# A change to a kernel

A Trainium2 kernel in raw Bass. Each change is traced through the code before it is run; then its result is given, and at the end why.

## The inputs

From the reference program:

~~~python
kernel_name = 'mk_adaln_d2_jaxref_r8_57b593'
~~~

The reference program's inputs, by name, type and shape:

~~~text
L0_attn_hidden_states: float32 [4, 256, 256]
L0_attn_W_qkvz: float32 [256, 12288]
L0_attn_W_ba: float32 [256, 64]
L0_attn_conv_w: float32 [8192, 4]
L0_attn_dt_bias: float32 [32]
L0_attn_A_log: float32 [32]
L0_attn_norm_weight: float32 [128]
L0_attn_W_out: float32 [4096, 256]
L0_ffn_wq_gate: int32 [704, 256]
L0_ffn_s_gate: float32 [704]
L0_ffn_wq_up: int32 [704, 256]
L0_ffn_s_up: float32 [704]
L0_ffn_wq_down: int32 [256, 704]
L0_ffn_s_down: float32 [256]
L0_c: float32 [4, 256]
L0_wmod: float32 [256, 1536]
L1_attn_wq: float32 [256, 256]
L1_attn_wk: float32 [256, 256]
L1_attn_wv: float32 [256, 256]
L1_attn_wo: float32 [256, 256]
L1_ffn_factors: float32 [8, 256, 256]
L1_ffn_bias: float32 [256]
L1_c: float32 [4, 256]
L1_wmod: float32 [256, 1536]
~~~

## The kernel

This version passes the check below. Parts that the changes do not touch are left out, as marked.

~~~python
import concourse.bass as bass
from concourse import mybir
from contextlib import ExitStack
import numpy as np
F32 = mybir.dt.float32
BF16 = mybir.dt.bfloat16
F32R = mybir.dt.float32r
I32 = mybir.dt.int32
ALU = mybir.AluOpType
ACT = mybir.ActivationFunctionType
AX = mybir.AxisListType
B, T, D = 4, 256, 256
P = 128
NC = T // P
NT = B * NC
KC = D // P
NKH, R = 16, 2
NVH = NKH * R
DK = 128
CW = 2 * DK + 2 * R * DK
# ... lines 21 to 26 stand in the diff
HREM = HID - (HT - 1) * P
NH1, HD = 16, 16
RANK = 8
MODS = 6
def build(nc, x_d, wqkvz_d, wba_d, convw_d, dtb_d, alog_d, nw_d, wout_d, wg_d, sg_d, wu_d, su_d, wd_d, sd_d,
# ... lines 32 to 34 left out
    def sem(name):
        if name not in sems:
            sems[name] = outer.enter_context(nc.semaphore(name))
        return sems[name]
    def wait(eng, name, value):
        if isinstance(value, int) and value <= 0:
            return
        eng.wait_ge(sem(name), value)
# ... lines 43 to 49 left out
    with outer:
        def sb(name, shape, dt=F32, ctx=outer):
            return ctx.enter_context(nc.sbuf_tensor(name, shape, dt))
# ... lines 53 to 60 stand in the diff
        hT = sb("hT", [P, KC, B * T])
        eye = sb("eye", [P, T])
# ... lines 63 to 67 left out
        mhalf = sb("mhalf", [P, NT])
# ... lines 69 to 96 left out
        def ln_scalar(act, i, layer, shift, scale):
            for b in range(B):
                act.wait_ge(sem("ln_tr"), i * B + b + 1)
                for k in range(KC):
                    nc.scalar.activation(hT[:, k, b * T:(b + 1) * T], bank[b % 2][:, k * T:(k + 1) * T],
                                         ACT.Identity, bias=modT[:, layer, shift * KC + k, b:b + 1],
                                         scale=modT[:, layer, scale * KC + k, b:b + 1]).then_inc(sem("ln_hT"), 1)
# ... lines 104 to 109 left out
        with ExitStack() as s0:
# ... lines 111 to 165 left out
            def _(dve):
# ... lines 167 to 170 left out
                for l in range(2):
                    dve.wait_ge(sem("mod_tr"), l + 1)
                    half = MODS * KC * B // 2
# ... lines 174 to 198 left out
                src = mrow[:].rearrange("b l (g n) -> b (l g) n", g=2)[:, :, 2 * D:3 * D]
# ... lines 200 to 241 left out
        acc = xn
        with ExitStack() as s1:
            rqk = sb("rqk", [P, KC, 2 * DK], ctx=s1)
            rvz = sb("rvz", [P, KC, 2 * R * DK], ctx=s1)
            wqk = [[sb(f"wqk_{part}{p}", [P, KC, 2 * DK], F32R, ctx=s1) for part in ("hi", "lo")] for p in range(2)]
            wvz = [[sb(f"wvz_{part}{p}", [P, KC, 2 * R * DK], F32R, ctx=s1) for part in ("hi", "lo")] for p in range(2)]
            wo = [sb(f"wo{p}", [P, R, D], ctx=s1) for p in range(2)]
            alb = [sb("alb0", [P, R, B * T], ctx=s1)[:], x[:].rearrange("p t d -> p (t d)").rearrange("p (r n) -> p r n", r=R)]
# ... lines 250 to 268 stand in the diff
            Dm = sb("Dm", [SLOTS, BLK, BLK], ctx=s1)
# ... lines 270 to 292 stand in the diff
            LEAD_QK, LEAD_GRAM, LEAD_VZ = 2 * B, 2 * B - 1, 3
            NG = NKH * B
# ... lines 295 to 307 left out
                        wait(nc.tensor, "bp", at(kh, b, 4))
# ... lines 309 to 318 left out
                wait(nc.tensor, "bp", at(kh, b, 4))
# ... lines 320 to 328 left out
                last.then_inc(sem("gram"), 1)
# ... lines 330 to 349 left out
            def pe_vt(kh, p, b):
# ... lines 351 to 353 left out
                for c in range(NC):
                    for h in range(R):
                        n = c * R + h
                        last = nc.tensor.transpose(bVT[:, n * P:(n + 1) * P], sv[b % 2][:, h, c * P:(c + 1) * P], ident)
                last.then_inc(sem("vt"), 1)
# ... lines 359 to 405 stand in the diff
                    o = bO[:, (c * R + h) * P:(c * R + h + 1) * P]
                    last = nc.tensor.matmul(o, block_of(p, b, h, 0, 0, c), Y[:, 0, h, :], start=True, stop=(c == 0))
                    if c == 1:
                        last = nc.tensor.matmul(o, block_of(p, b, h, 0, 1, 1), Y[:, 1, h, :], start=False, stop=True)
                last.then_inc(sem("o"), 1)
            def pe_ot(kh, p, b):
                wait(nc.tensor, "ogn", at(kh, b, 4, 4))
                v = at(kh, b, 2, 8)
                wait(nc.tensor, "vs", min(v, 2 * NG) if isinstance(v, int) else v)
                for h in range(R):
                    for c in range(NC):
                        n = h * NC + c
                        last = nc.tensor.transpose(bOT[:, n * P:(n + 1) * P], ogn[:, c, h, :], ident)
                last.then_inc(sem("ot"), 1)
# ... lines 420 to 427 stand in the diff
                    last = nc.tensor.matmul(bF[:, c * D:(c + 1) * D], OTs[:, h, c, :], wo[p][:, h, :],
# ... lines 429 to 431 left out
            def beside(kh, p, b, n):
                k2, b2 = shift(kh, b, n)
# ... lines 434 to 473 stand in the diff
                wait(nc.scalar, "silu_" + name, at(kh, b, 1))
                for t in range(2):
                    nc.scalar.activation(dst[:, t, :], bk[:, t * T:(t + 1) * T], ACT.Copy,
                                         scale=cw[p][:, first + t, TAPS - 1:TAPS]).then_inc(sem("tap0_" + name), 1)
            def act_silu_qk(kh, p, b):
                wait(nc.scalar, "conv_qk", at(kh, b, 6, 6))
                wait(nc.scalar, "gram", at(kh, b, 1, -1))
# ... lines 481 to 483 left out
                nc.scalar.activation(sqq[b % 2][:], sqk[b % 2][:], ACT.Square).then_inc(sem("square_qk"), 1)
            def act_silu_z(kh, p, b):
                wait(nc.scalar, "z_mm", at(kh, b, 1, 1))
                nc.scalar.activation(zs[:, b].rearrange("p c n -> p (c n)"), bZ[:], ACT.Silu).then_inc(sem("silu_z"), 1)
            def act_silu_v(kh, p, b):
                wait(nc.scalar, "conv_v", at(kh, b, 6, 6))
                wait(nc.scalar, "vt", at(kh, b, 1, -1))
# ... lines 491 to 522 stand in the diff
                nc.scalar.activation(wqk[p][0][:], rqk[:], ACT.Copy).then_inc(sem("wqk_high"), 1)
            def act_split_vz(kh, p):
                wait(nc.scalar, f"vz_in{p}", (kh - p) * 16 + 32)
                wait(nc.scalar, "z_mm", at(kh - 1, 0, 1))
                nc.scalar.activation(wvz[p][0][:], rvz[:], ACT.Copy).then_inc(sem("wvz_high"), 1)
            def act_turn(kh):
                wait(nc.scalar, "t_step", (kh + 1) * NTS)
                wait(nc.scalar, "t_out1", kh * 32)
                nc.scalar.activation(Tt[:], Tn[:].rearrange("s j i -> s i j"), ACT.Copy).then_inc(sem("t_turned"), 1)
            def act_ots(kh, p, b):
                wait(nc.scalar, "ot", at(kh, b, 1, 1))
                wait(nc.scalar, "f", at(kh, b, 1))
                nc.scalar.activation(OTs[:].rearrange("p h c t -> p (h c t)"), bOT[:], ACT.Copy).then_inc(sem("ots"), 1)
            def act_step(kh, p, b):
# ... lines 537 to 562 stand in the diff
                        wait(nc.vector, "tap0_" + name, at(kh, b, 2, 2))
                    else:
                        wait(nc.vector, "conv_" + name, at(kh, b, 6, 2 * (s - 2) + t + 1))
                    nc.vector.scalar_tensor_tensor(dst[:, t, s:T], bk[:, t * T:(t + 1) * T - s],
                                                   cw[p][:, first + t, TAPS - 1 - s:TAPS - s], dst[:, t, s:T],
                                                   ALU.mult, ALU.add).then_inc(sem("conv_" + name), 1)
# ... lines 569 to 582 left out
            def dve_split_vz(kh, p):
                wait(nc.vector, "wvz_high", kh + 1)
                nc.vector.tensor_tensor(wvz[p][1][:], rvz[:], wvz[p][0][:].bitcast(F32), ALU.subtract).then_inc(sem("wvz_split"), 1)
# ... lines 586 to 590 left out
            def dve_bet(kh, p):
                src = beta[:, :, kh * R:kh * R + R] if isinstance(kh, int) else beta[:, :, bass.ds(kh * R, R)]
# ... lines 593 to 606 stand in the diff
                                        ALU.mult).then_inc(sem("cj"), 1)
            def dve_bp(kh, p, b, h, g1=bG1):
# ... lines 609 to 612 left out
                nc.vector.scalar_tensor_tensor(BP[p][:, b, h, :, 0:T], g1[:].rearrange("p (x t) -> p x t", x=2), cj[i][:, 0, h:h + 1],
# ... lines 614 to 642 stand in the diff
                wait(nc.vector, "acc", at(kh, b, 1, 1 - B))
                nc.vector.tensor_tensor(a, a, bF[:], ALU.add).then_inc(sem("acc"), 1)
            def dve_step(kh, p, b):
                qk, gram, vz, last = (beside(kh, p, b, n) for n in (LEAD_QK, LEAD_GRAM, LEAD_VZ, -1))
                def taps_qk(n):
                    if qk:
                        dve_tap(*qk, "qk", bQK, cqk, 0, n)
                def taps_v(n):
                    if vz:
# ... lines 652 to 699 stand in the diff
            def pool_inverse_start(kh):
                wait(nc.gpsimd, "t_out0", kh * 32)
                wait(nc.gpsimd, "t_turned", kh)
                pool_step_done(nc.gpsimd.memset(Tn[:], 0.0), kh * NTS + 1)
# ... lines 704 to 711 stand in the diff
                    pool_step_done(nc.gpsimd.tensor_tensor(t, Dm[:, j, j + 1:BLK].unsqueeze(2).broadcast_to([SLOTS, r, c]),
                                                           Tn[:, j, 0:c].unsqueeze(1).broadcast_to([SLOTS, r, c]), ALU.mult),
                                   kh * NTS + 2 * j + 3)
# ... lines 715 to 727 stand in the diff
                    pool_inverse(kh + 1, *SPLIT[b])
            def sp_load_qk(kh):
                p = kh % 2
                wait(nc.sync, "wqk_split", kh)
                wait(nc.sync, "conv_qk", at(kh - 1, 0, 6))
                wait(nc.sync, "scan", at(kh - 1, 0, 4))
                nc.sync.dma_start(rqk[:], wqkvz_d[:, kh * CW:kh * CW + 2 * DK].rearrange("(k p) n -> p k n", p=P)).then_inc(sem(f"qk_in{p}"), 16)
                nc.sync.dma_start(cw[p][:, 0:2, :], convw_d[0:2 * NKH * P].rearrange("(x g p) s -> p x g s", x=2, p=P)[:, :, kh, :])\
                    .then_inc(sem(f"qk_in{p}"), 16)
                nc.sync.dma_start(alb[p].rearrange("p r t -> p (r t)"),
                                  alpha_dr[kh * R:(kh + 1) * R, :].rearrange("(o r) t -> o (r t)", o=1).broadcast_to([P, R * B * T]))\
                    .then_inc(sem(f"qk_in{p}"), 16)
            def sp_load_vz(kh):
# ... lines 741 to 743 left out
                nc.sync.dma_start(rvz[:], wqkvz_d[:, kh * CW + 2 * DK:(kh + 1) * CW].rearrange("(k p) n -> p k n", p=P)).then_inc(sem(f"vz_in{p}"), 16)
                nc.sync.dma_start(cw[p][:, 2:4, :], convw_d.rearrange("(g p) s -> p g s", p=P)[:, 2 * NKH + kh * R:2 * NKH + (kh + 1) * R, :])\
                    .then_inc(sem(f"vz_in{p}"), 16)
# ... lines 747 to 780 stand in the diff
                sp.dma_start(nw[:], nw_d.rearrange("(p o) -> p o", o=1)).then_inc(sem("nw_in"), 16)
                sp_load_qk(0)
                sp_load_vz(0)
                sp_load_qk(1)
# ... lines 785 to 798 stand in the diff
                    sp.dma_start(x[:, NC * b:NC * (b + 1), :], x_d[b].rearrange("(c p) d -> p c d", p=P)).then_inc(sem("x_in"), 16)
            LOOP = (1, NKH - 4)
            def steps(one, kh, p):
                for b in range(B):
                    one(kh, p, b)
            @block.tensor
            def _(pe):
                pe.wait_ge(sem("const1"), 1)
                for g in range(LEAD_QK):
# ... lines 808 to 814 left out
                    if 0 <= g - B < LEAD_VZ:
# ... lines 816 to 818 left out
                            pe_z(0, 0, b, c)
                        if b:
                            pe_vt(0, 0, b - 1)
                steps(pe_step, 0, 0)
                with pe.Fori(*LOOP, 2) as kh:
                    steps(pe_step, kh, 1)
                    steps(pe_step, kh + 1, 0)
                for kh in range(NKH - 3, NKH):
                    steps(pe_step, kh, kh % 2)
                pe_ot(NKH - 1, 1, B - 1)
                for c in range(NC):
                    pe_f(NKH - 1, 1, B - 1, c)
            @block.scalar
            def _(act):
# ... lines 833 to 846 left out
                        act_silu_v(0, 0, b)
                act_split_qk(2, 0)
                act_turn(0)
                steps(act_step, 0, 0)
                with act.Fori(*LOOP, 2) as kh:
                    steps(act_step, kh, 1)
                    steps(act_step, kh + 1, 0)
                for kh in range(NKH - 3, NKH):
                    steps(act_step, kh, kh % 2)
                act_ss(NKH - 1, 1, B - 1)
                act_ogn(NKH - 1, 1, B - 1)
                act_ots(NKH - 1, 1, B - 1)
            @block.vector
# ... lines 860 to 865 stand in the diff
                    kh, b = divmod(g, B)
# ... lines 867 to 880 left out
                    if 0 <= g - B < LEAD_VZ:
                        for n in range(1, TAPS):
                            dve_tap(0, 0, b, "v", bV, cv, 2, n)
                dve_split_qk(2, 0)
                dve.wait_ge(sem("acc0"), 1)
                steps(dve_step, 0, 0)
                with dve.Fori(*LOOP, 2) as kh:
                    steps(dve_step, kh, 1)
                    steps(dve_step, kh + 1, 0)
                for kh in range(NKH - 3, NKH):
                    steps(dve_step, kh, kh % 2)
                dve_og(NKH - 1, 1, B - 1)
                dve_acc(NKH - 1, 1, B - 1)
# ... lines 894 to 922 stand in the diff
            g = gates[:, layer, m, b, :].unsqueeze(1).broadcast_to([P, NC, D])
# ... lines 924 to 1048 left out
        with ExitStack() as s3:
# ... lines 1050 to 1097 left out
            def _(dve):
# ... lines 1099 to 1102 left out
                for n in range(2 * 2 * KC):
                    th, i, m = n // 4, n // 2 % 2, n % 2
                    src, cols = bank[4 + n % 4][:], slice(th * 512, (th + 1) * 512)
# ... lines 1106 to 1348 left out
~~~

## The check

Each version is built for the chip and then run in the instruction-level simulator with its race detector on. The run must end, and the outputs must be finite and agree with the reference within bounds. A version can fail by a data race, a semaphore race, a deadlock, NaN or inf, wrong values, a read of memory that it has not written, or a refusal by the build. The simulator fills memory that was never written with NaN and refuses most reads of bytes that still belong to an earlier tile.

## Change 1, to the kernel above

~~~diff
--- before.py
+++ after.py
@@ -21,6 +21,7 @@
 TAPS = 4
 BLK = 32
 NBLK = P // BLK
+HALF = P // 2
 SLOTS = NC * NBLK * B * R
 HID = 704
 HT = (HID + P - 1) // P
@@ -53,8 +54,8 @@
         bank = [outer.enter_context(nc.psum_tensor(f"bank{i}", [P, 512], F32)) for i in range(8)]
         alpha_dr = nc.dram_tensor("alpha_scratch", [NVH, B * T], F32, kind="Internal").ap()
         gates_dr = nc.dram_tensor("gates_scratch", [2 * 2, B, D], F32, kind="Internal").ap()
-        blkin_dr = nc.dram_tensor("blk_in_scratch", [NC, NBLK, B * R, BLK, BLK], F32, kind="Internal").ap()
-        tinv_dr, ttin_dr = (nc.dram_tensor(name, [NBLK, B, NC, R, BLK, BLK], F32, kind="Internal").ap()
+        blkin_dr = nc.dram_tensor("blk_in_scratch", [B, NBLK, NC, R, BLK, BLK], F32, kind="Internal").ap()
+        tinv_dr, ttin_dr = (nc.dram_tensor(name, [B, NBLK, NC, R, BLK, BLK], F32, kind="Internal").ap()
                             for name in ("tinv_scratch", "tinv_t_scratch"))
         x = sb("x", [P, NT, D])
         xn = sb("xn", [P, NT, D])
@@ -250,19 +251,17 @@
             cw = [sb(f"cw{p}", [P, 4, TAPS], ctx=s1) for p in range(2)]
             bet = [sb(f"bet{p}", [P, NT, R], ctx=s1) for p in range(2)]
             nw = sb("nw", [P, 1], ctx=s1)
-            negoff = sb("negoff", [P, P], ctx=s1)
             ones = sb("ones", [P, 1], ctx=s1)
-            npow = sb("npow", [P, 4], ctx=s1)
-            nscale = sb("nscale", [P, 4], ctx=s1)
+            npow = sb("npow", [P, 8], ctx=s1)
             cqk = sb("cqk", [P, 2, T], ctx=s1)
             sqk = [sb(f"sqk{i}", [P, 2, T], ctx=s1) for i in range(2)]
             sqq = [sb(f"sqq{i}", [P, 2, T], ctx=s1) for i in range(2)]
             cv = sb("cv", [P, R, T], ctx=s1)
             sv = [sb(f"sv{i}", [P, R, T], ctx=s1) for i in range(2)]
-            nrm = [sb(f"nrm{i}", [P, 4], ctx=s1) for i in range(2)]
+            pin = [sb(f"pin{i}", [P, 8], ctx=s1) for i in range(2)]
             rcn = [sb(f"rcn{i}", [P, 2], ctx=s1) for i in range(2)]
             cj = [sb(f"cj{i}", [P, NC, R], ctx=s1) for i in range(2)]
-            vsc = [sb(f"vsc{p}", [P, B, 4], ctx=s1) for p in range(2)]
+            vsc = [sb(f"vsc{p}", [P, B, 8], ctx=s1) for p in range(2)]
             E1 = sb("E1", [P, R, T], ctx=s1)
             E2 = sb("E2", [P, R, P], ctx=s1)
             BP = [sb(f"BP{p}", [P, B, R, 2, T + P], ctx=s1) for p in range(2)]
@@ -270,23 +269,20 @@
             Tn = sb("Tn", [SLOTS, BLK, BLK], ctx=s1)
             Tt = sb("Tt", [SLOTS, BLK, BLK], ctx=s1)
             tmp = sb("tmp", [SLOTS, 256], ctx=s1)
-            T32 = sb("T32", [P, B, NC * R, P], ctx=s1)
-            W32 = sb("W32", [P, B, NC * R, P], ctx=s1)
+            U = sb("U", [P, B, NC * R, HALF], ctx=s1)
+            UT = sb("UT", [P, B, NC * R, P], ctx=s1)
+            A1 = sb("A1", [P, 2 * NC * R, BLK], ctx=s1)
+            A2 = sb("A2", [P, 2 * NC * R, HALF], ctx=s1)
             zs = hT[:].rearrange("p k n -> p (k n)").rearrange("p (b c n) -> p b c n", b=B, c=NC)
             Vs = sb("Vs", [P, B, NC, R, DK], ctx=s1)
-            MTs = sb("MTs", [P, NC, R, P], ctx=s1)
-            xs = sb("xs", [P, 3, R, DK], ctx=s1)
             R2 = sb("R2", [P, R, DK], ctx=s1)
             Y = sb("Y", [P, NC, R, DK], ctx=s1)
-            og = [sb(f"og{i}", [P, NC, R, DK], ctx=s1) for i in range(2)]
+            og = [sb(f"og{i}", [P, NC, R, DK + 1], ctx=s1) for i in range(2)]
             ogn = sb("ogn", [P, NC, R, DK], ctx=s1)
-            junk = sb("junk", [P, DK], ctx=s1)
-            ss = sb("ss", [P, 4], ctx=s1)
-            sse = sb("sse", [P, 4], ctx=s1)
-            ro = sb("ro", [P, 4], ctx=s1)
+            junk = sb("junk", [P, DK + 1], ctx=s1)
             OTs = sb("OTs", [P, R, NC, P], ctx=s1)
-            bQK, bG2, bV, bZ, bVT, bMT, bX, bO = bank
-            bG1, bOT, bF = bQK, bVT, bMT
+            bQK, bG2, bV, bZ, bVT, bF, bX, bO = bank
+            bG1, bOT, bU = bQK, bVT, bO
             NTS = 2 + 2 * (BLK - 1)
             def at(kh, b, per, k=0):
                 return kh * (B * per) + (b * per + k)
@@ -359,47 +355,60 @@
             def block_of(p, b, h, x, c, i):
                 o = i * P if c == 0 else T
                 return BP[p][:, b, h, x, o:o + P]
-            def pe_mt(kh, p, b):
-                wait(nc.tensor, f"t_in0{b}", (kh + 1) * 64)
-                wait(nc.tensor, "acc", at(kh, b, 1, -1))
-                for c in range(NC):
-                    for h in range(R):
-                        last = nc.tensor.matmul(bMT[:, (c * R + h) * P:(c * R + h + 1) * P], T32[:, b, c * R + h, :],
-                                                block_of(p, b, h, 1, c, c), start=True, stop=True)
-                last.then_inc(sem("mt"), 1)
-            def pe_half(kh, b, n):
+            def pe_merge(kh, p, g, stage):
+                n = 2 * kh + g
+                if stage == 0:
+                    for b in (2 * g, 2 * g + 1):
+                        wait(nc.tensor, f"t_in0{b}", (kh + 1) * 48)
+                        wait(nc.tensor, f"t_in1{b}", (kh + 1) * 64)
+                    wait(nc.tensor, "og", at(kh, g, 2))
+                else:
+                    wait(nc.tensor, "u_evac", n * 6 + (1, 4, 5)[stage - 1])
+                for i in range(2):
+                    b = 2 * g + i
+                    for m in range(NC * R):
+                        c, h = divmod(m, R)
+                        s = i * NC * R + m
+                        low = BP[p][:, b, h, 1, (T if c else 0):(T if c else 0) + P]
+                        o32, o64 = slice(s * BLK, (s + 1) * BLK), slice(s * HALF, (s + 1) * HALF)
+                        l1 = slice(256 + s * BLK, 256 + (s + 1) * BLK)
+                        if stage == 0:
+                            nc.tensor.matmul(bU[32:64, o32], low[0:32, 32:64], U[0:32, b, m, 0:32], start=True, stop=True)
+                            last = nc.tensor.matmul(bU[96:128, o32], low[64:96, 96:128], U[64:96, b, m, 0:32], start=True, stop=True)
+                        elif stage == 1:
+                            nc.tensor.matmul(bU[0:32, l1], A1[32:64, s, :], UT[32:64, b, m, 32:64], start=True, stop=True)
+                            nc.tensor.matmul(bU[64:96, l1], A1[96:128, s, :], UT[96:128, b, m, 96:128], start=True, stop=True)
+                            last = nc.tensor.matmul(bU[32:64, l1], UT[32:64, b, m, 32:64], A1[32:64, s, :], start=True, stop=True)
+                        elif stage == 2:
+                            last = nc.tensor.matmul(bU[64:128, o64], low[0:64, 64:128], U[0:64, b, m, :], start=True, stop=True)
+                        else:
+                            last = nc.tensor.matmul(bU[0:64, o64], A2[64:128, s, :], UT[64:128, b, m, 64:128], start=True, stop=True)
+                last.then_inc(sem("u_mm"), 1)
+            def pe_solve(kh, p, b, n):
+                half = bX[:, n % 2 * 256:n % 2 * 256 + 256]
                 if n == 0:
                     wait(nc.tensor, "y", at(kh, b, 2))
-                return bX[:, (n + b) % 2 * 256:(n + b) % 2 * 256 + 256]
-            def reader(kh, b, n):
-                if n in (3, 8):
-                    return "y", at(kh, b, 2, 1 if n == 3 else 2)
-                return "x_add", at(kh, b, 7, n + 1 if n < 3 else n)
-            def pe_product(kh, p, b, n):
-                half = pe_half(kh, b, n)
-                c = 0 if n < 4 else 1
-                if n == 3:
-                    wait(nc.tensor, f"t_in1{b}", (kh + 1) * 64)
-                if n == 0:
-                    wait(nc.tensor, "mt_evac", at(kh, b, 1, 1))
+                    wait(nc.tensor, "u_evac", (2 * kh + b // 2) * 6 + 6)
                     wait(nc.tensor, "vs", at(kh, b, 2, 2))
+                elif n == 1:
+                    wait(nc.tensor, "y", at(kh, b, 2, 1))
                 else:
-                    wait(nc.tensor, *reader(kh, b, n - 1))
+                    wait(nc.tensor, "r2", at(kh, b, 1, 1))
                 for h in range(R):
-                    if n in (3, 8):
-                        lhs, rhs = W32[:, b, c * R + h, :], xs[:, 2, h, :]
-                    elif n == 4:
+                    if n == 0:
+                        lhs, rhs = UT[:, b, h, :], Vs[:, b, 0, h, :]
+                    elif n == 1:
                         lhs, rhs = block_of(p, b, h, 1, 0, 1), Y[:, 0, h, :]
                     else:
-                        r = n if c == 0 else n - 5
-                        lhs = MTs[:, c, h, :]
-                        rhs = xs[:, r - 1, h, :] if r else (Vs[:, b, 0, h, :] if c == 0 else R2[:, h, :])
+                        lhs, rhs = UT[:, b, R + h, :], R2[:, h, :]
                     last = nc.tensor.matmul(half[:, h * P:(h + 1) * P], lhs, rhs, start=True, stop=True)
                 last.then_inc(sem("x_mm"), 1)
             def pe_o(kh, p, b, c):
                 if c == 0:
                     wait(nc.tensor, "y", at(kh, b, 2, 1))
                     wait(nc.tensor, "og", at(kh, b, 2))
+                    if b == 1:
+                        wait(nc.tensor, "u_evac", (2 * kh + 1) * 6 + 6)
                 else:
                     wait(nc.tensor, "y", at(kh, b, 2, 2))
                 for h in range(R):
@@ -420,8 +429,7 @@
             def pe_f(kh, p, b, c):
                 if c == 0:
                     wait(nc.tensor, "ots", at(kh, b, 1, 1))
-                    v = at(kh, b, 1, 2)
-                    wait(nc.tensor, "mt_evac", min(v, NG) if isinstance(v, int) else v)
+                    wait(nc.tensor, "acc", at(kh, b, 1))
                     if b == 0:
                         wait(nc.tensor, "wo_scaled", kh + 1)
                 for h in range(R):
@@ -434,40 +442,60 @@
                 return (k2, (p + (b + n) // B) % 2, b2) if exists(kh, b, n) else None
             def pe_step(kh, p, b):
                 qk, gram, vz, vt, last = (beside(kh, p, b, n) for n in (LEAD_QK, LEAD_GRAM, LEAD_VZ, LEAD_VZ - 1, -1))
-                pe_mt(kh, p, b)
                 if gram:
                     pe_gram0(*gram)
                     pe_gram1(*gram)
-                pe_product(kh, p, b, 0)
+                if b == 1:
+                    pe_merge(kh, p, 1, 0)
+                if b:
+                    pe_solve(kh, p, b, 0)
                 if vt:
                     pe_vt(*vt)
-                pe_product(kh, p, b, 1)
+                if b == 1:
+                    pe_merge(kh, p, 1, 1)
+                if b:
+                    pe_solve(kh, p, b, 1)
                 if vz:
                     pe_v(*vz, 0)
-                pe_product(kh, p, b, 2)
+                if b == 1:
+                    pe_merge(kh, p, 1, 2)
                 if vz:
                     pe_v(*vz, 1)
-                pe_product(kh, p, b, 3)
+                if b == 1:
+                    pe_merge(kh, p, 1, 3)
+                if b == 0:
+                    pe_merge(kh, p, 0, 0)
+                if b:
+                    pe_solve(kh, p, b, 2)
                 if qk:
                     pe_qk(*qk, 0)
-                pe_product(kh, p, b, 4)
+                if b == 0:
+                    pe_merge(kh, p, 0, 1)
+                if last:
+                    pe_ot(*last)
                 if qk:
                     pe_qk(*qk, 1)
-                pe_o(kh, p, b, 0)
-                if last:
-                    pe_ot(*last)
-                pe_product(kh, p, b, 5)
+                if b == 0:
+                    pe_merge(kh, p, 0, 2)
                 if last:
                     pe_f(*last, 0)
-                pe_product(kh, p, b, 6)
+                if b == 0:
+                    pe_merge(kh, p, 0, 3)
+                else:
+                    pe_o(kh, p, b, 0)
                 if last:
                     pe_f(*last, 1)
-                pe_product(kh, p, b, 7)
+                if b == 0:
+                    pe_solve(kh, p, b, 0)
                 if vz:
                     pe_z(*vz, 0)
-                pe_product(kh, p, b, 8)
+                if b == 0:
+                    pe_solve(kh, p, b, 1)
                 if vz:
                     pe_z(*vz, 1)
+                if b == 0:
+                    pe_solve(kh, p, b, 2)
+                    pe_o(kh, p, b, 0)
                 pe_o(kh, p, b, 1)
             def act_tap0(kh, p, b, name, bk, dst, first):
                 wait(nc.scalar, name + "_mm", at(kh, b, 1, 1))
@@ -491,32 +519,48 @@
                 nc.scalar.activation(sv[b % 2][:], cv[:], ACT.Silu).then_inc(sem("silu_v"), 1)
             def act_vs(kh, p, b):
                 wait(nc.scalar, "vt", at(kh, b, 1, 1))
-                wait(nc.scalar, "vsc", at(kh, b, 1, 1))
+                wait(nc.scalar, "pow", at(kh, b, 1, 1))
                 for c in range(NC):
                     nc.scalar.activation(Vs[:, b, c], bVT[:, c * 256:(c + 1) * 256].rearrange("p (h d) -> p h d", h=R), ACT.Copy,
                                          scale=vsc[p][:, b, 2 + c:3 + c]).then_inc(sem("vs"), 1)
             def act_y(kh, p, b, c):
-                n = 3 if c == 0 else 8
-                wait(nc.scalar, "x_mm", at(kh, b, 9, n + 1))
+                n = 0 if c == 0 else 2
+                wait(nc.scalar, "x_mm", at(kh, b, 3, n + 1))
                 if c == 0:
                     wait(nc.scalar, "o", at(kh, b, 2))
-                nc.scalar.activation(Y[:, c], bX[:, (n + b) % 2 * 256:(n + b) % 2 * 256 + 256].rearrange("p (h d) -> p h d", h=R),
+                nc.scalar.activation(Y[:, c], bX[:, n % 2 * 256:n % 2 * 256 + 256].rearrange("p (h d) -> p h d", h=R),
                                      ACT.Copy).then_inc(sem("y"), 1)
+            def act_merge(kh, p, g, stage):
+                bs = slice(2 * g, 2 * g + 2)
+                wait(nc.scalar, "u_mm", (2 * kh + g) * 4 + stage + 1)
+                def level1(r):
+                    return bU[r, 256:512].rearrange("p (b m n) -> p b m n", b=2, m=NC * R)
+                if stage == 0:
+                    nc.scalar.activation(A1[:].rearrange("p s n -> p (s n)"), bU[:, 0:256], ACT.Copy, scale=-1.0).then_inc(sem("u_evac"), 1)
+                elif stage == 1:
+                    nc.scalar.activation(U[32:64, bs, :, 0:32], level1(slice(32, 64)), ACT.Copy).then_inc(sem("u_evac"), 1)
+                    nc.scalar.activation(UT[0:32, bs, :, 32:64], level1(slice(0, 32)), ACT.Copy).then_inc(sem("u_evac"), 1)
+                    nc.scalar.activation(UT[64:96, bs, :, 96:128], level1(slice(64, 96)), ACT.Copy).then_inc(sem("u_evac"), 1)
+                elif stage == 2:
+                    nc.scalar.activation(A2[64:128].rearrange("p s n -> p (s n)"), bU[64:128, :], ACT.Copy, scale=-1.0).then_inc(sem("u_evac"), 1)
+                else:
+                    nc.scalar.activation(UT[0:64, bs, :, 64:128], bU[0:64, :].rearrange("p (b m n) -> p b m n", b=2, m=NC * R),
+                                         ACT.Copy).then_inc(sem("u_evac"), 1)
             def act_ss(kh, p, b):
-                wait(nc.scalar, "ro", at(kh, b, 2, -1))
+                wait(nc.scalar, "pow", at(kh, b, 1, 7))
                 for c in range(NC):
                     wait(nc.scalar, "og", at(kh, b, 2, c + 1))
                     for h in range(R):
                         n = c * R + h
                         wait(nc.scalar, "ss", at(kh, b, 4, n))
-                        nc.scalar.activation(junk[:], og[b % 2][:, c, h, :], ACT.Square, accum_out=ss[:, n:n + 1]).then_inc(sem("ss"), 1)
+                        nc.scalar.activation(junk[:], og[b % 2][:, c, h, :], ACT.Square, accum_out=pin[b % 2][:, 4 + n:5 + n]).then_inc(sem("ss"), 1)
             def act_ogn(kh, p, b):
-                wait(nc.scalar, "ro", at(kh, b, 2, 2))
+                wait(nc.scalar, "pow", at(kh, b, 1, 9))
                 wait(nc.scalar, "ot", at(kh, b, 1))
                 for c in range(NC):
                     for h in range(R):
                         n = c * R + h
-                        nc.scalar.activation(ogn[:, c, h, :], og[b % 2][:, c, h, :], ACT.Copy, scale=ro[:, n:n + 1]).then_inc(sem("ogn"), 1)
+                        nc.scalar.activation(ogn[:, c, h, :], og[b % 2][:, c, h, 0:DK], ACT.Copy, scale=vsc[p][:, b, 4 + n:5 + n]).then_inc(sem("ogn"), 1)
             def act_split_qk(kh, p):
                 wait(nc.scalar, f"qk_in{p}", (kh - p) * 24 + 48)
                 wait(nc.scalar, "qk_mm", at(kh - 1, 0, 1))
@@ -537,26 +581,49 @@
                 qk, vz, vt, last = (beside(kh, p, b, n) for n in (LEAD_QK, LEAD_VZ, LEAD_VZ - 1, -1))
                 if last:
                     act_ss(*last)
+                if b == 1:
+                    act_merge(kh, p, 1, 0)
                 if vt:
                     act_silu_z(*vt)
+                if b:
+                    act_y(kh, p, b, 0)
+                if vt:
                     act_vs(*vt)
+                if b == 1:
+                    act_merge(kh, p, 1, 1)
                 if vz:
                     act_tap0(*vz, "v", bV, cv, 2)
-                act_y(kh, p, b, 0)
+                if b == 1:
+                    act_merge(kh, p, 1, 2)
+                if b == 0:
+                    act_merge(kh, p, 0, 0)
                 if last:
                     act_ogn(*last)
+                if b == 1:
+                    act_merge(kh, p, 1, 3)
+                if b:
+                    act_y(kh, p, b, 1)
+                if b == 0:
+                    act_merge(kh, p, 0, 1)
+                if last:
+                    act_ots(*last)
                 if qk:
                     act_tap0(*qk, "qk", bQK, cqk, 0)
-                if last:
-                    act_ots(*last)
+                if b == 0:
+                    act_merge(kh, p, 0, 2)
                 if b == B - 1 and exists(kh, b, 1):
                     act_turn(kh + 1)
                 if vz:
                     act_silu_v(*vz)
+                if b == 0:
+                    act_merge(kh, p, 0, 3)
                 splits(kh, p, b, act_split_qk, act_split_vz)
-                act_y(kh, p, b, 1)
+                if b == 0:
+                    act_y(kh, p, b, 0)
                 if qk:
                     act_silu_qk(*qk)
+                if b == 0:
+                    act_y(kh, p, b, 1)
             def dve_tap(kh, p, b, name, bk, dst, first, s):
                 for t in range(2):
                     if s == 1:
@@ -593,14 +660,15 @@
                 nc.vector.tensor_copy(bet[p][:], src).then_inc(sem("bet"), 1)
             def dve_wo(kh, p):
                 wait(nc.vector, "wo_in", (kh + 1) * 16)
+                wait(nc.vector, "nw_scaled", 1)
                 nc.vector.tensor_scalar(wo[p][:], wo[p][:], nw[:, 0:1], None, ALU.mult).then_inc(sem("wo_scaled"), 1)
             def dve_scales(kh, p, b):
                 i = b % 2
                 wait(nc.vector, "gram", at(kh, b, 1, 1))
-                wait(nc.vector, "vsc", at(kh, b, 1, -1))
-                nc.vector.scalar_tensor_tensor(nrm[i][:], bG2[:, 256:260], 1e-6, nscale[:], ALU.add, ALU.mult).then_inc(sem("nrm"), 1)
+                wait(nc.vector, "pow", at(kh, b, 1, -1))
+                nc.vector.tensor_scalar(pin[i][:, 0:4], bG2[:, 256:260], 1e-6, None, ALU.add).then_inc(sem("nrm"), 1)
                 wait(nc.vector, "nrm", at(kh, b, 1, 1))
-                nc.vector.reciprocal(rcn[i][:], nrm[i][:, 2:4]).then_inc(sem("rcn"), 1)
+                nc.vector.reciprocal(rcn[i][:], pin[i][:, 2:4]).then_inc(sem("rcn"), 1)
                 wait(nc.vector, "rcn", at(kh, b, 1, 1))
                 wait(nc.vector, "bet", kh + 1)
                 nc.vector.tensor_tensor(cj[i][:], bet[p][:, NC * b:NC * (b + 1), :], rcn[i][:].unsqueeze(2).broadcast_to([P, NC, R]),
@@ -614,29 +682,17 @@
                                                E1[:, h, :].unsqueeze(1).broadcast_to([P, 2, T]), ALU.mult, ALU.mult).then_inc(sem("bp"), 1)
                 nc.vector.scalar_tensor_tensor(BP[p][:, b, h, :, T:T + P], bG2[:, 0:2 * P].rearrange("p (x t) -> p x t", x=2), cj[i][:, 1, h:h + 1],
                                                E2[:, h, :].unsqueeze(1).broadcast_to([P, 2, P]), ALU.mult, ALU.mult).then_inc(sem("bp"), 1)
-            def dve_mt(kh, p, b):
-                wait(nc.vector, "mt", at(kh, b, 1, 1))
-                nc.vector.tensor_tensor(MTs[:].rearrange("p c h t -> p (c h) t"), bMT[:].rearrange("p (n t) -> p n t", t=P),
-                                        negoff[:].unsqueeze(1).broadcast_to([P, NC * R, P]), ALU.mult).then_inc(sem("mt_evac"), 1)
-            def dve_x(kh, p, b, n):
-                wait(nc.vector, "x_mm", at(kh, b, 9, n + 1))
-                half = bX[:, (n + b) % 2 * 256:(n + b) % 2 * 256 + 256].rearrange("p (h d) -> p h d", h=R)
-                if n == 4:
-                    wait(nc.vector, "x_add", at(kh, b, 7, 3))
-                    nc.vector.tensor_tensor(R2[:], Vs[:, b, 1], half, ALU.subtract).then_inc(sem("x_add"), 1)
-                else:
-                    rhs = Vs[:, b, 0] if n < 4 else R2[:]
-                    if n == 5:
-                        wait(nc.vector, "x_add", at(kh, b, 7, 4))
-                    nc.vector.tensor_tensor(xs[:, n if n < 4 else n - 5], rhs, half, ALU.add).then_inc(sem("x_add"), 1)
+            def dve_r2(kh, p, b):
+                wait(nc.vector, "x_mm", at(kh, b, 3, 2))
+                nc.vector.tensor_tensor(R2[:], Vs[:, b, 1], bX[:, 256:512].rearrange("p (h d) -> p h d", h=R), ALU.subtract).then_inc(sem("r2"), 1)
             def dve_og(kh, p, b):
                 for c in range(NC):
                     wait(nc.vector, "o", at(kh, b, 2, 2))
                     wait(nc.vector, "silu_z", at(kh, b, 1, 1))
                     if c == 0:
                         wait(nc.vector, "ogn", at(kh, b, 4, -4))
-                    nc.vector.scalar_tensor_tensor(og[b % 2][:, c].rearrange("p h d -> p (h d)"), bO[:, c * 256:(c + 1) * 256],
-                                                   vsc[p][:, b, c:c + 1], zs[:, b, c, :], ALU.mult, ALU.mult).then_inc(sem("og"), 1)
+                    nc.vector.scalar_tensor_tensor(og[b % 2][:, c, :, 0:DK], bO[:, c * 256:(c + 1) * 256].rearrange("p (h d) -> p h d", h=R),
+                                                   vsc[p][:, b, c:c + 1], zs[:, b, c, :].rearrange("p (h d) -> p h d", h=R), ALU.mult, ALU.mult).then_inc(sem("og"), 1)
             def dve_acc(kh, p, b):
                 wait(nc.vector, "f", at(kh, b, 1, 1))
                 a = acc[:, NC * b:NC * (b + 1), :].rearrange("p c d -> p (c d)")
@@ -652,48 +708,40 @@
                         dve_tap(*vz, "v", bV, cv, 2, n)
                 if last:
                     dve_og(*last)
-                dve_mt(kh, p, b)
                 if b == 0:
                     dve_wo(kh, p)
                 if gram and gram[2] == 0:
                     dve_bet(gram[0], gram[1])
-                dve_x(kh, p, b, 0)
                 if gram:
                     dve_scales(*gram)
-                dve_x(kh, p, b, 1)
-                if gram:
                     dve_bp(*gram, 0)
-                dve_x(kh, p, b, 2)
+                if b:
+                    dve_r2(kh, p, b)
                 if gram:
                     dve_bp(*gram, 1)
-                taps_v(1)
-                dve_x(kh, p, b, 4)
-                taps_v(2)
-                taps_qk(1)
-                dve_x(kh, p, b, 5)
-                taps_v(3)
-                dve_x(kh, p, b, 6)
-                taps_qk(2)
-                dve_x(kh, p, b, 7)
-                taps_qk(3)
+                for n in range(1, TAPS):
+                    taps_v(n)
+                for n in range(1, TAPS):
+                    taps_qk(n)
                 if last:
                     dve_acc(*last)
+                if b == 0:
+                    dve_r2(kh, p, b)
                 if qk:
                     for n in range(2 * R):
                         dve_scan(*qk, n)
                 splits(kh, p, b, dve_split_qk, dve_split_vz)
-            def pool_vsc(kh, p, b):
-                wait(nc.gpsimd, "nrm", at(kh, b, 1, 1))
-                wait(nc.gpsimd, "og", at(kh - 2, b, 2, 2))
-                nc.gpsimd.tensor_tensor(vsc[p][:, b, :], nrm[b % 2][:], npow[:], ALU.pow).then_inc(sem("vsc"), 1)
-            def pool_ro(kh, p, b):
-                wait(nc.gpsimd, "ss", at(kh, b, 4, 4))
-                wait(nc.gpsimd, "ro", at(kh, b, 2))
-                nc.gpsimd.tensor_scalar(sse[:], ss[:], 1.0 / DK, 1e-6, ALU.mult, ALU.add).then_inc(sem("ro"), 1)
-                wait(nc.gpsimd, "ro", at(kh, b, 2, 1))
-                wait(nc.gpsimd, "ogn", at(kh, b, 4))
-                nc.gpsimd.tensor_tensor(ro[:], sse[:], mhalf[:, 0:4], ALU.pow).then_inc(sem("ro"), 1)
-            SPLIT = {0: (0, 3), 1: (3, 16), 2: (16, 25), 3: (25, BLK - 1)}
+            def pool_pow(gram, last):
+                lo, hi = (0 if gram else 4), (8 if last else 4)
+                if gram:
+                    kh, p, b = gram
+                    wait(nc.gpsimd, "nrm", at(kh, b, 1, 1))
+                if last:
+                    kh, p, b = last
+                    wait(nc.gpsimd, "ss", at(kh, b, 4, 4))
+                    wait(nc.gpsimd, "og", at(kh, b, 2, 2))
+                nc.gpsimd.tensor_tensor(vsc[p][:, b, lo:hi], pin[b % 2][:, lo:hi], npow[:, lo:hi], ALU.pow).then_inc(sem("pow"), 1)
+            SPLIT = {0: (0, 0), 1: (0, 14), 2: (14, 24), 3: (24, BLK - 1)}
             def pool_step_done(ins, value):
                 ins.then_inc(sem("t_step"), 1)
                 wait(nc.gpsimd, "t_step", value)
@@ -704,8 +752,8 @@
                 pool_step_done(nc.gpsimd.affine_select(out=Tn[:], in_=Tn[:], compare_op=ALU.not_equal, fill=1.0, base=0,
                                                        pattern=[[1, BLK], [-1, BLK]], channel_multiplier=0), kh * NTS + 2)
             def pool_inverse(kh, lo, hi):
-                if lo == 0:
-                    wait(nc.gpsimd, "blk_in", (kh + 1) * 16)
+                if lo == 0 and hi > 0:
+                    wait(nc.gpsimd, "blk_in", (kh + 1) * 16 * B)
                 for j in range(lo, hi):
                     r, c = BLK - 1 - j, j + 1
                     t = tmp[:, 0:r * c].rearrange("p (i c) -> p i c", c=c)
@@ -715,13 +763,9 @@
                     pool_step_done(nc.gpsimd.tensor_tensor(Tn[:, j + 1:BLK, 0:c], Tn[:, j + 1:BLK, 0:c], t, ALU.subtract),
                                    kh * NTS + 2 * j + 4)
                     if kh == 0 and j % 8 == 7:
-                        pool_vsc(1, 1, j // 8)
+                        pool_pow((1, 1, j // 8), None)
             def pool_step(kh, p, b):
-                last, gram = beside(kh, p, b, -1), beside(kh, p, b, LEAD_GRAM)
-                if last:
-                    pool_ro(*last)
-                if gram:
-                    pool_vsc(*gram)
+                pool_pow(beside(kh, p, b, LEAD_GRAM), beside(kh, p, b, -1))
                 if kh + 1 < NKH:
                     if b == 0:
                         pool_inverse_start(kh + 1)
@@ -747,34 +791,42 @@
             def sp_load_wo(kh):
                 wait(nc.sync, "f", at(kh - 1, 0, 1))
                 nc.sync.dma_start(wo[kh % 2][:], wout_d[kh * R * DK:(kh + 1) * R * DK, :].rearrange("(h p) n -> p h n", p=DK)).then_inc(sem("wo_in"), 16)
-            def sp_blocks_in(kh):
-                wait(nc.sync, "bp", at(kh, B - 1, 4, 4))
+            PER_B = SLOTS // B
+            def sp_blocks_in(kh, b):
+                wait(nc.sync, "bp", at(kh, b, 4, 4))
+                wait(nc.sync, "blk_in", kh * 16 * B)
                 for n in range(NBLK):
                     r = slice(n * BLK, (n + 1) * BLK)
                     for c in range(NC):
                         i = (T if c else 0) + n * BLK
-                        nc.sync.dma_start(blkin_dr[c, n].rearrange("u j i -> j u i"),
-                                          BP[kh % 2][r, :, :, 1, i:i + BLK].rearrange("j b h i -> j (b h) i")).then_inc(sem("blk_dr"), 16)
-                wait(nc.sync, "blk_dr", (kh + 1) * 16 * NC * NBLK)
-                nc.sync.dma_start(Dm[:].rearrange("s j i -> s (j i)"), blkin_dr.rearrange("c n u j i -> (c n u) (j i)")).then_inc(sem("blk_in"), 16)
+                        nc.sync.dma_start(blkin_dr[b, n, c].rearrange("h j i -> j h i"),
+                                          BP[kh % 2][r, b, :, 1, i:i + BLK]).then_inc(sem(f"blk_dr{b}"), 16)
+            def sp_blocks_turn(kh, b):
+                wait(nc.sync, f"blk_dr{b}", (kh + 1) * 16 * NC * NBLK)
+                wait(nc.sync, "t_step", kh * NTS)
+                nc.sync.dma_start(Dm[b * PER_B:(b + 1) * PER_B].rearrange("s j i -> s (j i)"),
+                                  blkin_dr[b].rearrange("n c h j i -> (n c h) (j i)")).then_inc(sem("blk_in"), 16)
             def sp_blocks_out(kh):
                 wait(nc.sync, "t_step", (kh + 1) * NTS)
                 for i, (dr, src) in enumerate(((tinv_dr, Tn), (ttin_dr, Tt))):
                     if i == 1:
                         wait(nc.sync, "t_turned", kh + 1)
                     for b in range(B):
-                        wait(nc.sync, f"t_in{i}{b}", kh * 64)
-                    for c in range(NC):
-                        half = slice(c * SLOTS // NC, (c + 1) * SLOTS // NC)
-                        nc.sync.dma_start(dr[:, :, c].rearrange("n b h j i -> (n b) h (j i)"), src[half].rearrange("s j i -> s (j i)"))\
-                            .then_inc(sem(f"t_out{i}"), 16)
+                        wait(nc.sync, f"t_in{i}{b}", kh * (48, 64)[i])
+                    for g in range(2):
+                        nc.sync.dma_start(dr[2 * g:2 * g + 2].rearrange("b n c h j i -> (b n c h) (j i)"),
+                                          src[2 * g * PER_B:2 * (g + 1) * PER_B].rearrange("s j i -> s (j i)")).then_inc(sem(f"t_out{i}"), 16)
                 for b in range(B):
                     wait(nc.sync, "y", at(kh - 1, b, 2, 2))
-                    for i, (dst, dr) in enumerate(((T32, tinv_dr), (W32, ttin_dr))):
-                        wait(nc.sync, f"t_out{i}", (kh + 1) * 32)
-                        for n in range(NBLK):
-                            r = slice(n * BLK, (n + 1) * BLK)
-                            nc.sync.dma_start(dst[r, b, :, r], dr[n, b].rearrange("c h j i -> j (c h) i")).then_inc(sem(f"t_in{i}{b}"), 16)
+                    wait(nc.sync, "t_out0", (kh + 1) * 32)
+                    for n in range(NBLK - 1):
+                        r = slice(n * BLK, (n + 1) * BLK)
+                        nc.sync.dma_start(U[r, b, :, n % 2 * BLK:(n % 2 + 1) * BLK], tinv_dr[b, n].rearrange("c h j i -> j (c h) i"))\
+                            .then_inc(sem(f"t_in0{b}"), 16)
+                    wait(nc.sync, "t_out1", (kh + 1) * 32)
+                    for n in range(NBLK):
+                        r = slice(n * BLK, (n + 1) * BLK)
+                        nc.sync.dma_start(UT[r, b, :, r], ttin_dr[b, n].rearrange("c h j i -> j (c h) i")).then_inc(sem(f"t_in1{b}"), 16)
             block = s1.enter_context(nc.Block())
             @block.sync
             def _(sp):
@@ -785,14 +837,27 @@
                 sp_load_vz(1)
                 sp_load_wo(0)
                 sp.wait_ge(sem("zero"), 2)
-                for kh in range(-1, NKH - 1):
-                    sp_blocks_in(kh + 1)
+                for b in range(B):
+                    sp_blocks_in(0, b)
+                for b in range(B):
+                    sp_blocks_turn(0, b)
+                sp_load_qk(2)
+                for b in range(B - 1):
+                    sp_blocks_in(1, b)
+                sp_blocks_out(0)
+                for kh in range(NKH - 1):
+                    for b in range(B - 1):
+                        sp_blocks_turn(kh + 1, b)
+                    sp_blocks_in(kh + 1, B - 1)
+                    sp_blocks_turn(kh + 1, B - 1)
                     if kh + 3 < NKH:
                         sp_load_qk(kh + 3)
-                    if 0 <= kh and kh + 2 < NKH:
+                    if kh + 2 < NKH:
                         sp_load_vz(kh + 2)
-                    if 0 <= kh:
-                        sp_load_wo(kh + 1)
+                    sp_load_wo(kh + 1)
+                    if kh + 2 < NKH:
+                        for b in range(B - 1):
+                            sp_blocks_in(kh + 2, b)
                     sp_blocks_out(kh + 1)
                 sp.wait_ge(sem("scan"), 4 * NG)
                 for b in range(B):
@@ -860,6 +925,7 @@
             def _(dve):
                 dve.wait_ge(sem("const1"), 1)
                 dve.wait_ge(sem("nw_in"), 16)
+                nc.vector.tensor_scalar(nw[:], nw[:], float(DK) ** 0.5, None, ALU.mult).then_inc(sem("nw_scaled"), 1)
                 dve_split_qk(0, 0)
                 dve_split_vz(0, 0)
                 for g in range(LEAD_QK):
@@ -894,29 +960,24 @@
             @block.gpsimd
             def _(pool):
                 n = 0
-                for t, v in ((negoff[:], -1.0), (ones[:], 1.0), (npow[:, 0:2], -0.5), (npow[:, 2:4], 0.5),
-                             (nscale[:, 0:2], float(DK)), (nscale[:, 2:4], 1.0)):
+                for t, v in ((ones[:], 1.0), (npow[:, 0:2], -0.5), (npow[:, 2:4], 0.5), (npow[:, 4:8], -0.5),
+                             (og[0][:, :, :, DK:DK + 1], (DK * DK * 1e-6) ** 0.5), (og[1][:, :, :, DK:DK + 1], (DK * DK * 1e-6) ** 0.5)):
                     nc.gpsimd.memset(t, v).then_inc(sem("const1a"), 1)
-                    n += 1
-                pool.wait_ge(sem("const1a"), n)
-                for m in range(NBLK):
-                    r = slice(m * BLK, (m + 1) * BLK)
-                    nc.gpsimd.memset(negoff[r, r], 0.0).then_inc(sem("const1a"), 1)
                     n += 1
                 pool.wait_ge(sem("const1a"), n)
                 nc.gpsimd.memset(tmp[:], 0.0).then_inc(sem("const1"), 1)
                 pool.wait_ge(sem("const1"), 1)
-                for t in (T32, W32):
+                for t in (U, UT):
                     nc.gpsimd.memset(t[:].rearrange("p b u t -> p (b u t)"), 0.0).then_inc(sem("zero"), 1)
                 nc.gpsimd.memset(acc[:].rearrange("p t d -> p (t d)"), 0.0).then_inc(sem("acc0"), 1)
                 for b in range(B):
-                    pool_vsc(0, 0, b)
+                    pool_pow((0, 0, b), None)
                 pool_inverse_start(0)
                 pool_inverse(0, 0, BLK - 1)
                 for kh in range(NKH):
                     for b in range(B):
                         pool_step(kh, kh % 2, b)
-                pool_ro(NKH - 1, 1, B - 1)
+                pool_pow(None, (NKH - 1, 1, B - 1))
         mid.close()
         gates = sb("gates", [P, 2, 2, B, D])
         def residual(ch, t_out, b, branch, layer, m, mark):
~~~

### Trace

1. The diff, hunk by hunk.
- `HALF` = 64 is added.
- `blkin_dr`, `tinv_dr` and `ttin_dr` become b-major.
- `negoff`, `nscale`, `MTs`, `xs`, `ss`, `sse`, `ro`, `T32` and `W32` go. `U`, `UT`, `A1`, `A2` and `pin` come, `vsc` and `npow` widen to 8, and `og` and `junk` widen to 129.
- Bank 5 becomes `bF` alone, and `bU` aliases `bO` (bank 7).
- `pe_mt` and `pe_product` become `pe_merge` (`u_mm`, `u_evac`) and `pe_solve` (`x_mm`, 3 per step).
- `pe_step`, `act_step` and `dve_step` are reordered, and `act_merge` and `dve_r2` are added.
- `pool_vsc` and `pool_ro` fuse into `pool_pow` (`pow`).
- `SPLIT` and the SP block DMAs change to per-b units, and `nw` is prescaled.

2. Space. The removed `T32` and `W32` (16384 bytes), `MTs` (2048) and `xs` (3072) exceed `U` 4096, `UT` 8192, `A1` 1024 and `A2` 2048. SBUF use falls.

3. Algebra of the merge. `low[0:32,32:64]` as lhsT with `U[0:32,..,0:32]` gives L21·T11 on partitions 32:64, and ACT negates it into `A1`. Stage 1 gives T22·A1 = T21 and, with the operands swapped, its transpose on 0:32. Rows 64:96 get the transpose for the lower pair. Stage 2 takes `U[0:64]`, whose [0:32,32:64] is the memset zero. Stage 3 gives the transposed 64-block into `UT[0:64,..,64:128]`. Columns are s·32 up to 256, 256+s·32 up to 512, and s·64 up to 512. `UT` is then the whole T transposed, and `pe_solve` computes T·V, then the subtraction, then T·R2. The values are right.

4. Is the normalisation preserved? `og` is now larger by sqrt(128). The extra column squares to DK²·1e-6, so the sum is DK²(mean+1e-6). The power -0.5 and the larger `og` leave 1/sqrt(DK), which `nw` multiplied by sqrt(DK) restores. It cancels exactly.

5. `pow` counts, with g = 4kh+b. The prologue gives 4, and `j % 8 == 7` at j = 7, 15, 23 gives 3 more, so step g brings the count to g+8. Gram g+7 has count g+8, matching `at(kh, b, 1, 1)`. Last = g-1 needs (g-1)+9, matching `act_ogn`. `act_ss(g)` overwrites `pin[..4:8]` last read for g-2 at count g+7, its wait value. `dve_scales(g)` waits g-1, the count of gram g-2. The final call makes 72 = 63+9.

6. Does one `vsc[p][:, b, lo:hi]` serve both gram and last? They differ by 8 = 2B steps, so p, b and b%2 are equal. Overwriting `vsc` 0:4 is covered by the `og` wait on last. At the tail gram is None and lo = 4. That suspicion closes.

7. Bank 7 between owners. Stage 0 for g = 0 waits `og` 8kh, and for g = 1 waits 8kh+2, both after the previous `dve_og`. `u_evac` rises 1, 3, 1, 1; stages wait 1, 4, 5, and consumers wait 6. `pe_o` in step 1 waits (2kh+1)·6+6. ACT waits each `u_mm`. For kh = 0 the values are 1, 4, 5, 6, then 7, 10, 11, 12. PE and readers never share the bank.

8. Row tiles in one bank. Stage 0 sends rows 0 to quadrant 1 and rows 64 to quadrant 3. Stage 1 sends rows 32 to quadrants 0 and 1, and rows 96 to quadrant 2. The Trainium skill's PSUM page reports the measured collision for different row tiles in one bank × quadrant, and within each stage these are distinct; between stages PE waits for `u_evac`. Its TensorE page admits tile positions at 0/32/64/96.

9. `act_merge` stage 0 reads `bU[:, 0:256]` on all 128 partitions though the matmuls wrote only 32:64 and 96:128. At kh = 0 the others hold whatever bank 7 had from the setup phase, whose lines are left out. Only `A1[32:64]` and `A1[96:128]` are read later, so even a NaN there reaches no result. A residual risk stays.

10. `bX`. Solve 0 uses half 0, solve 1 half 1, solve 2 half 0. Solve 1 waits for the first `y`, solve 2 waits `r2`, and the next solve 0 waits both `y`. `R2` is rewritten only after `x_mm` 3g+2, past the previous solve 2. No overlap.

11. Deadlock in step b = 0. PE runs merge 0, qk0, merge 1, ot, qk1, merge 2, f0, merge 3, f1, solve 0, z0, solve 1, z1, solve 2, o. ACT runs merge 0, ogn, merge 1, ots, tap0 qk, merge 2, silu_v, merge 3, splits, y0, silu_qk, y1. Each ACT wait has its PE producer earlier. `pe_ot` needs `vs` 2g+6, given by `act_vs` at g+2. DVE does `acc` before `r2`, and f1 precedes solve 0. `act_split_vz(kh+2)` would need z of g+4, issued in the next step, if called at b = 0. The body of `splits` is left out, so no cycle follows from the printed lines.

12. Step b = 1. PE merge 1 waits only ACT merge 0. v1 precedes merge 3, while ACT does tap0 v then merge 2. `dve_r2` sits after `dve_bp(0)`, and solve 2 precedes qk0. No cycle.

13. SP. `blocks_in(kh,b)` waits `blk_in` 64kh before reusing `blkin_dr`. Turns wait `blk_dr{b}` 128(kh+1) and `t_step`. Pool waits 64(kh+1), all four turns. `bp` of (kh+1,3) arrives in DVE step (kh,0), before Pool's b = 1. `blocks_in(kh+2,0..2)` need `bp` from steps (kh,1..3), independent of `blocks_out(kh+1)`. Loads into `U` are 3·16 = 48 and into `UT` 64, each after `y(kh-1,b)`. For kh = 14 the guard stops at (15,3).

14. The riskiest new access is the reuse of bank 7 by the merges, closed by `wait(nc.tensor, "og", at(kh, g, 2))` and the `u_evac` waits. The unseen `splits` placement and the full-partition read of stage 0 leave some doubt. The forecast is that the version passes.

Verdict before the run: it passes the check (chance of passing: 77 in 100).

### Result

The version read memory that it had not written, or went out of bounds.

~~~text
RuntimeError: Attempt to read data for psum tensor bank7 (id: 8) accessed memory that's partially uninitialized
~~~

## Trying a fix

Step 9 found it: `act_merge` stage 0 reads `bU[:, 0:256]`, which is `bank7`, on 128 partitions, while stage 0 of `pe_merge` wrote only 32:64 and 96:128. Leaving the rest unread in `A1` does not help: the simulator refuses the `partially uninitialized` read itself.

~~~diff
--- before.py
+++ after.py
@@ -364,5 +364,5 @@
                     wait(nc.tensor, "og", at(kh, g, 2))
                 else:
-                    wait(nc.tensor, "u_evac", n * 6 + (1, 4, 5)[stage - 1])
+                    wait(nc.tensor, "u_evac", n * 7 + (2, 5, 6)[stage - 1])
                 for i in range(2):
                     b = 2 * g + i
@@ -389,5 +389,5 @@
                 if n == 0:
                     wait(nc.tensor, "y", at(kh, b, 2))
-                    wait(nc.tensor, "u_evac", (2 * kh + b // 2) * 6 + 6)
+                    wait(nc.tensor, "u_evac", (2 * kh + b // 2) * 7 + 7)
                     wait(nc.tensor, "vs", at(kh, b, 2, 2))
                 elif n == 1:
@@ -409,5 +409,5 @@
                     wait(nc.tensor, "og", at(kh, b, 2))
                     if b == 1:
-                        wait(nc.tensor, "u_evac", (2 * kh + 1) * 6 + 6)
+                        wait(nc.tensor, "u_evac", (2 * kh + 1) * 7 + 7)
                 else:
                     wait(nc.tensor, "y", at(kh, b, 2, 2))
@@ -537,5 +537,6 @@
                     return bU[r, 256:512].rearrange("p (b m n) -> p b m n", b=2, m=NC * R)
                 if stage == 0:
-                    nc.scalar.activation(A1[:].rearrange("p s n -> p (s n)"), bU[:, 0:256], ACT.Copy, scale=-1.0).then_inc(sem("u_evac"), 1)
+                    for r in (slice(32, 64), slice(96, 128)):
+                        nc.scalar.activation(A1[r].rearrange("p s n -> p (s n)"), bU[r, 0:256], ACT.Copy, scale=-1.0).then_inc(sem("u_evac"), 1)
                 elif stage == 1:
                     nc.scalar.activation(U[32:64, bs, :, 0:32], level1(slice(32, 64)), ACT.Copy).then_inc(sem("u_evac"), 1)
~~~

Stage 0 now reads exactly the two quadrants that its matmuls wrote, and the later stages already read only written rows. `u_evac` rises 2, 3, 1, 1 for each group, so the stage waits become 2, 5, 6 and both consumers wait for 7. All three waits on it are changed. No space is added. The remaining risk is a fault that the early stop hid, such as an order involving left-out `splits` or `dve_bp` lines. A pass is likely. Chance of passing: 80 in 100.

The patched version passed the check.

The run confirms that narrowing the stage 0 copy suffices, with `u_evac` counts 2, 5, 6 and 7; the patched version was not run on a chip. The patch cures the fault: the unwritten strips are no longer read, and no other order between engines is added. The merge stays whole. It gives up one wide copy for two narrow ones and one more increment per group. The printed lines show no other such read.

## Why change 1 failed

The deciding rule is the check's own: no evacuating ScalarE copy may read unwritten PSUM, whoever uses the copy. The read is likely the first one, kh = 0, g = 0, because step 0 issues that merge before its own `pe_o`, the first printed writer of the whole bank. By g = 1, `pe_o` has filled it.

Before the change, in the printed lines, bank 7 had only `pe_o` as writer in this phase, 256 columns per `c` on 128 partitions, and `dve_og` waited for both.

By the code a chip would not be harmed (not run): stage 1 reads `A1` only at 32:64 and 96:128. All stage 0 matmuls use `start=True`, so stale bank contents are not added in.

The trace in hindsight. Step 9 went wrong in its weighing. It set the read aside with "even a NaN there reaches no result". That answers whether the output is right, while the stated check also fails a version for the read alone.

The step left open whether the setup phase had filled bank 7. No printed line writes partitions 0:32 and 64:96 of it before the first merge: `pe_o` for b = 0 comes after `pe_merge(kh, p, 0, 0)`. That made the read the leading risk for the forecast.

Step 14 named bank 7 reuse as riskiest but closed it with the `og` wait, which is `at(0, 0, 2)` = 0 on the first trip, so `wait` returns without waiting. It orders owners and initialises nothing. The counts in steps 5, 7 and 10 and the `vs` count in step 11 hold, and the patched version ran to the end with no second fault.

To carry over. When a PSUM bank gets an additional, earlier user whose matmuls fill only some partition strips, compare the evacuating read with those strips on the first trip, before any full-bank write. Under this check an unwritten row counts even if its copy is never used.
